# A change to a kernel

A Trainium2 kernel in raw Bass. Each change is traced through the code before it is run; then its result is given, and at the end why.

## The inputs

From the reference program:

~~~python
kernel_name = 'mk_adaln_ffn_d1_seqx_r8_fa1f01'
~~~

The reference program's inputs, by name, type and shape:

~~~text
x: float32 [128, 32, 512]
cond_128: float32 [128, 128]
L0_cond_W0: float32 [128, 128]
L0_cond_b0: float32 [128]
L0_cond_W1: float32 [128, 128]
L0_cond_b1: float32 [128]
L0_cond_W2: float32 [128, 8]
L0_cond_b2: float32 [8]
L0_cond_weight: float32 [8, 32, 32, 1]
L0_cond_bias_k: float32 [8, 32]
L0_ffn_W_base: float32 [512, 512]
L0_ffn_gate_W: float32 [8, 512]
L0_ffn_A: float32 [8, 8, 512]
L0_ffn_B: float32 [8, 512, 8]
~~~

## The kernel

This version passes the check below.

~~~python
import concourse.bass as bass
from concourse import mybir
from contextlib import ExitStack
def adaln_moe_ffn_kernel(nc, x, cond, w0, b0, w1, b1, w2, b2, mix_w, mix_b, w_base, gate_w, lora_a, lora_b, out):
    f32, f32r = mybir.dt.float32, mybir.dt.float32r
    ALU = mybir.AluOpType
    ACT = mybir.ActivationFunctionType
    AX = mybir.AxisListType
    P = 128
    BATCH, CH, D = x.shape
    K = mix_w.shape[0]
    E, R, _ = lora_a.shape
    ER = E * R
    GA = ER + E
    SPT = P // CH
    TILES = BATCH // SPT
    C = D // P
    SLOTS = 4
    GROUPS = TILES // SLOTS
    QUAD = 32
    PARTS = P // QUAD
    HALF = D // 2
    WIDE = D + GA
    LOW = -3.0e38
    PER_ROUND = 8
    ROUNDS = CH // PER_ROUND
    x_tiles = x.rearrange("(t s) c d -> t (s c) d", s=SPT)
    out_tiles = out.rearrange("(t s) c d -> t (s c) d", s=SPT)
    ctx = ExitStack()
    with ctx:
        def sb(name, shape, dt=f32):
            return ctx.enter_context(nc.sbuf_tensor(name, shape, dt))
        def sem(name):
            return ctx.enter_context(nc.semaphore(name))
        ident = sb("ident", [P, P])
        ones = sb("ones", [P, P])
        ones_r = sb("ones_r", [P, P], f32r)
        cond_sb = sb("cond_sb", [P, P])
        condT = sb("condT", [P, P])
        w0_sb = sb("w0_sb", [P, P])
        w1_sb = sb("w1_sb", [P, P])
        w2_sb = sb("w2_sb", [P, K])
        b0_col = sb("b0_col", [P, 1])
        b1_col = sb("b1_col", [P, 1])
        b2_row = sb("b2_row", [1, K])
        h1T = sb("h1T", [P, P])
        h2T = sb("h2T", [P, P])
        att_max = sb("att_max", [P, 1])
        att_neg = sb("att_neg", [P, 1])
        att_exp = sb("att_exp", [P, K])
        att_sum = sb("att_sum", [P, 1])
        att_inv = sb("att_inv", [P, 1])
        att = sb("att", [P, K])
        att_parts = sb("att_parts", [P, PARTS, QUAD])
        attT = sb("attT", [P, BATCH], f32r)
        mix_raw = sb("mix_raw", [P, CH + 1, CH])
        mix_parts = sb("mix_parts", [P, CH + 1, CH])
        mix_reps = sb("mix_reps", [P, CH + 1, SPT, CH], f32r)
        warm = sb("warm", [P, 1])
        agg_bd = sb("agg_bd", [P, TILES, SPT, CH])
        agg_b = sb("agg_b", [P, TILES])
        w_nat = sb("w_nat", [P, C, D])
        wT_hi = sb("wT_hi", [P, C, WIDE], f32r)
        wT_lo = sb("wT_lo", [P, C, WIDE], f32r)
        ga_nat = sb("ga_nat", [GA, D])
        b_nat = sb("b_nat", [P, C, ER])
        b_twice = sb("b_twice", [P, C, 2, ER])
        bT_hi = sb("bT_hi", [P, D], f32r)
        bT_lo = sb("bT_lo", [P, D], f32r)
        w_sum = sb("w_sum", [P, D])
        ga_sum = sb("ga_sum", [P, GA])
        x_sb = sb("x_sb", [P, SLOTS, D])
        xb = sb("xb", [P, SLOTS, D])
        xb_part = sb("xb_part", [P, 2, D])
        y_hi = sb("y_hi", [P, 2, C, P], f32r)
        y_lo = sb("y_lo", [P, 2, C, P], f32r)
        ga = sb("ga", [P, GA + 6])
        top8 = sb("top8", [P, 8])
        taken = sb("taken", [P, 8])
        rest = sb("rest", [P, E + 6])
        chosen = sb("chosen", [P, E])
        gap = sb("gap", [P, 2, E])
        gap_exp = sb("gap_exp", [P, 2, E])
        gate = sb("gate", [P, E])
        gate_total = sb("gate_total", [P, 1])
        gate_inv = sb("gate_inv", [P, 1])
        hs = sb("hs", [P, ER])
        hs_parts = sb("hs_parts", [P, 2, 2, ER])
        hsT = sb("hsT", [P, 2, P], f32r)
        o_sb = sb("o_sb", [P, SLOTS, D])
        ps = ctx.enter_context(nc.psum_tensor("ps", [P, 8, 512], f32))
        YT, HT, OA, OB = 0, 2, 4, 6
        ident_ready, ones_ready = sem("ident_ready"), sem("ones_ready")
        raw_zeroed, bd_zeroed, warm_ready = sem("raw_zeroed"), sem("bd_zeroed"), sem("warm_ready")
        fill_step = sem("fill_step")
        cond_in, w0_in, w1_in, w2_in = sem("cond_in"), sem("w0_in"), sem("w1_in"), sem("w2_in")
        b0_in, b1_in, b2_in = sem("b0_in"), sem("b1_in"), sem("b2_in")
        mix_in, ga_in, b_in = sem("mix_in"), sem("ga_in"), sem("b_in")
        w_in = [sem(f"w_in{a}") for a in range(C)]
        mix_hi_ready, mix_parted, mix_ready = sem("mix_hi_ready"), sem("mix_parted"), sem("mix_ready")
        condT_ps, condT_ready = sem("condT_ps"), sem("condT_ready")
        h_ps, h_ready = sem("h_ps"), sem("h_ready")
        logits_ps, att_step, att_exp_ready = sem("logits_ps"), sem("att_step"), sem("att_exp_ready")
        att_ready, attT_ps, attT_ready = sem("att_ready"), sem("attT_ps"), sem("attT_ready")
        wT_ps, w_hi_ready, w_lo_ready = sem("wT_ps"), sem("w_hi_ready"), sem("w_lo_ready")
        gaT_ps, ga_hi_ready, ga_lo_ready = sem("gaT_ps"), sem("ga_hi_ready"), sem("ga_lo_ready")
        b_copied, bT_ps, b_hi_ready, b_lo_ready = sem("b_copied"), sem("bT_ps"), sem("b_hi_ready"), sem("b_lo_ready")
        agg_ps, agg_ready, aggb_ready = sem("agg_ps"), sem("agg_ready"), sem("aggb_ready")
        aggb_ps = sem("aggb_ps")
        wsum_ps, wsum_ready, gasum_ps, gasum_ready = sem("wsum_ps"), sem("wsum_ready"), sem("gasum_ps"), sem("gasum_ready")
        x_in = [sem(f"x_in{k}") for k in range(SLOTS)]
        stored = [sem(f"stored{k}") for k in range(SLOTS)]
        mixed = sem("mixed")
        yhi_ready, ylo_ready = sem("yhi_ready"), sem("ylo_ready")
        ga_done = sem("ga_done")
        gate_step = sem("gate_step")
        gap_ready, gap_exp_ready = sem("gap_ready"), sem("gap_exp_ready")
        hs_ready, hsT_ps, hsT_ready = sem("hs_ready"), sem("hsT_ps"), sem("hsT_ready")
        lora_done, half_ready, out_ready = sem("lora_done"), sem("half_ready"), sem("out_ready")
        xb_step, xb_ready = sem("xb_step"), sem("xb_ready")
        hs_step = sem("hs_step")
        LINKS = 8
        block = ctx.enter_context(nc.Block())
        @block.sync
        def _(sp):
            sp.dma_start(cond_sb[:], cond).then_inc(cond_in, 16)
            sp.dma_start(w0_sb[:], w0).then_inc(w0_in, 16)
            sp.dma_start(w1_sb[:], w1).then_inc(w1_in, 16)
            sp.wait_ge(raw_zeroed, 1)
            for q in range(PARTS):
                rows = slice(q * QUAD, q * QUAD + K)
                sp.dma_start(mix_raw[rows, 0:CH, :], mix_w.rearrange("k o i a -> k o (i a)")).then_inc(mix_in, 16)
                sp.dma_start(mix_raw[rows, CH, :], mix_b).then_inc(mix_in, 16)
            sp.dma_start(w2_sb[:], w2).then_inc(w2_in, 16)
            for a in range(C):
                sp.dma_start(w_nat[:, a], w_base[a * P:(a + 1) * P, :]).then_inc(w_in[a], 16)
            for k in range(SLOTS):
                sp.dma_start(x_sb[:, k], x_tiles[k]).then_inc(x_in[k], 16)
            def step(t, k, first, last, turn):
                if not first:
                    sp.wait_ge(out_ready, t)
                    sp.dma_start(out_tiles[t - 1], o_sb[:, (k - 1) % SLOTS]).then_inc(stored[(k - 1) % SLOTS], 16)
                if not turn:
                    sp.wait_ge(mixed, t + 1)
                    sp.wait_ge(xb_ready, t + 1)
                    sp.dma_start(x_sb[:, k], x_tiles[t + SLOTS]).then_inc(x_in[k], 16)
            for k in range(SLOTS):
                step(k, k, k == 0, False, False)
            with sp.Fori(1, GROUPS - 1) as g:
                for k in range(SLOTS):
                    step(g * SLOTS + k, k, False, False, False)
            for k in range(SLOTS):
                step((GROUPS - 1) * SLOTS + k, k, False, k == SLOTS - 1, True)
            sp.wait_ge(out_ready, TILES)
            sp.dma_start(out_tiles[TILES - 1], o_sb[:, SLOTS - 1]).then_inc(stored[SLOTS - 1], 16)
            for k in range(SLOTS):
                sp.wait_ge(stored[k], 16 * GROUPS)
        @block.gpsimd
        def _(pool):
            nc.gpsimd.memset(ident[:], 0.0).then_inc(fill_step, 1)
            pool.dma_start(b0_col[:], b0.rearrange("(p a) -> p a", a=1)).then_inc(b0_in, 16)
            pool.wait_ge(fill_step, 1)
            nc.gpsimd.affine_select(out=ident[:], in_=ident[:], compare_op=ALU.not_equal, fill=1.0, base=0,
                                    pattern=[[-1, P]], channel_multiplier=1).then_inc(ident_ready, 1)
            pool.dma_start(b1_col[:], b1.rearrange("(p a) -> p a", a=1)).then_inc(b1_in, 16)
            pool.dma_start(b2_row[:], b2.rearrange("(a k) -> a k", a=1)).then_inc(b2_in, 16)
            nc.gpsimd.memset(ones[:], 1.0).then_inc(ones_ready, 1)
            nc.gpsimd.memset(att_parts[:], 0.0).then_inc(ones_ready, 1)
            nc.gpsimd.memset(ones_r[:].bitcast(f32), 1.0).then_inc(ones_ready, 1)
            pool.dma_start(ga_nat[0:ER, :], lora_a.rearrange("e r d -> (e r) d")).then_inc(ga_in, 16)
            pool.dma_start(ga_nat[ER:GA, :], gate_w).then_inc(ga_in, 16)
            half = TILES // 2
            nc.gpsimd.memset(agg_bd[:, half:TILES], 0.0).then_inc(bd_zeroed, 1)
            for a in range(C):
                pool.dma_start(b_nat[:, a].rearrange("p (e r) -> p e r", e=E),
                               lora_b.rearrange("e (a p) r -> a p e r", p=P)[a]).then_inc(b_in, 16)
            nc.gpsimd.memset(ga[:], LOW).then_inc(ones_ready, 1)
            nc.gpsimd.memset(taken[:], LOW).then_inc(ones_ready, 1)
            pool.wait_ge(b_in, 16 * C)
            nc.gpsimd.tensor_copy(b_twice[:, :, 0], b_nat[:]).then_inc(b_copied, 1)
            nc.gpsimd.tensor_copy(b_twice[:, :, 1], b_nat[:]).then_inc(b_copied, 1)
            pool.wait_ge(wsum_ready, 1)
            pool.wait_ge(aggb_ready, SPT)
            def step(t, k, turn, peeled):
                pool.wait_ge(x_in[k], 16 * turn + 16)
                nc.gpsimd.tensor_tensor(xb_part[:, k % 2], w_sum[:],
                                        agg_b[:, bass.ds(t, 1)].to_broadcast([P, D]), ALU.mult).then_inc(xb_step, 1)
                pool.wait_ge(xb_step, t + 1)
                if not peeled:
                    pool.wait_ge(out_ready, t - SLOTS + 1)
                nc.gpsimd.tensor_tensor(xb[:, k], xb_part[:, k % 2], x_sb[:, k], ALU.add).then_inc(xb_ready, 1)
            for k in range(SLOTS):
                step(k, k, 0, True)
            with pool.Fori(1, GROUPS) as g:
                for k in range(SLOTS):
                    step(g * SLOTS + k, k, g, False)
        @block.scalar
        def _(act):
            act.wait_ge(warm_ready, 1)
            nc.scalar.activation(warm[:], warm[:], ACT.Gelu)
            def w_hi(a):
                act.wait_ge(wT_ps, a + 1)
                nc.scalar.activation(wT_hi[:, :, a * P:(a + 1) * P], ps[:, 2 + a % 2, :].rearrange("p (c n) -> p c n", c=C),
                                     ACT.Copy).then_inc(w_hi_ready, 1)
            def agg(r):
                bank = 4 + 2 * (r % 2)
                act.wait_ge(agg_ps, r + 1)
                for s in range(SPT):
                    rows = slice(s * CH, (s + 1) * CH)
                    src = ps[rows, bank:bank + 2, :].rearrange("p a n -> p (a n)") \
                        .rearrange("p (o t s) -> p s t o", s=SPT, t=TILES)[:, s]
                    nc.scalar.copy(agg_bd[rows, :, s, r * PER_ROUND:(r + 1) * PER_ROUND], src).then_inc(agg_ready, 1)
            act.wait_ge(h_ps, 1)
            act.wait_ge(b0_in, 16)
            nc.scalar.activation(h1T[:], ps[:, 0, P:2 * P], ACT.Gelu, bias=b0_col[:]).then_inc(h_ready, 1)
            act.wait_ge(h_ps, 2)
            act.wait_ge(b1_in, 16)
            nc.scalar.activation(h2T[:], ps[:, 0, 2 * P:3 * P], ACT.Gelu, bias=b1_col[:]).then_inc(h_ready, 1)
            act.wait_ge(att_step, 2)
            nc.scalar.activation(att_exp[:], ps[:, 0, 3 * P:3 * P + K], ACT.Exp, bias=att_neg[:],
                                 accum_out=att_sum[:]).then_inc(att_exp_ready, 1)
            w_hi(0)
            w_hi(1)
            act.wait_ge(gaT_ps, 1)
            nc.scalar.activation(wT_hi[:, :, D:WIDE], ps[:, 1, 0:C * GA].rearrange("p (c n) -> p c n", c=C),
                                 ACT.Copy).then_inc(ga_hi_ready, 1)
            act.wait_ge(bd_zeroed, 2)
            agg(0)
            w_hi(2)
            agg(1)
            w_hi(3)
            agg(2)
            agg(3)
            act.wait_ge(bT_ps, 1)
            nc.scalar.activation(bT_hi[:], ps[:, 2, :], ACT.Copy).then_inc(b_hi_ready, 1)
            act.wait_ge(gasum_ps, 1)
            nc.scalar.activation(ga_sum[:], ps[:, 3, 0:GA], ACT.Copy).then_inc(gasum_ready, 1)
            def yhi(t, k):
                act.wait_ge(mixed, t + 1)
                nc.scalar.activation(y_hi[:, k % 2], ps[:, YT + k % 2, :].rearrange("p (c n) -> p c n", c=C),
                                     ACT.Copy).then_inc(yhi_ready, 1)
            def copy_hsT(t, k):
                act.wait_ge(hsT_ps, t + 1)
                nc.scalar.activation(hsT[:, k % 2], ps[:, HT, 0:P], ACT.Copy, scale=2.0).then_inc(hsT_ready, 1)
            yhi(0, 0)
            yhi(1, 1)
            act.wait_ge(wsum_ps, 1)
            nc.scalar.activation(w_sum[:], ps[:, 3, :], ACT.Copy).then_inc(wsum_ready, 1)
            def step(t, k, first, last):
                if not first:
                    copy_hsT(t - 1, (k - 1) % SLOTS)
                act.wait_ge(gap_ready, t + 1)
                nc.scalar.activation(gap_exp[:, k % 2], gap[:, k % 2], ACT.Exp).then_inc(gap_exp_ready, 1)
                if not last:
                    yhi(t + 2, k)
            for k in range(SLOTS):
                step(k, k, k == 0, False)
            with act.Fori(1, GROUPS - 1) as g:
                for k in range(SLOTS):
                    step(g * SLOTS + k, k, False, False)
            for k in range(SLOTS):
                step((GROUPS - 1) * SLOTS + k, k, False, k >= SLOTS - 2)
            copy_hsT(TILES - 1, SLOTS - 1)
        @block.vector
        def _(dve):
            nc.vector.memset(warm[:], 0.0).then_inc(warm_ready, 1)
            nc.vector.memset(mix_raw[:], 0.0).then_inc(raw_zeroed, 1)
            half = TILES // 2
            nc.vector.memset(agg_bd[:, 0:half // 2], 0.0)
            dve.wait_ge(condT_ps, 1)
            nc.vector.tensor_copy(condT[:], ps[:, 0, 0:P]).then_inc(condT_ready, 1)
            nc.vector.memset(agg_bd[:, half // 2:half], 0.0).then_inc(bd_zeroed, 1)
            def w_lo(a):
                dve.wait_ge(w_hi_ready, a + 1)
                cols = slice(a * P, (a + 1) * P)
                nc.vector.tensor_tensor(wT_lo[:, :, cols], ps[:, 2 + a % 2, :].rearrange("p (c n) -> p c n", c=C),
                                        wT_hi[:, :, cols].bitcast(f32), ALU.subtract).then_inc(w_lo_ready, 1)
            dve.wait_ge(mix_in, 16 * 2 * PARTS)
            nc.vector.tensor_copy(mix_parts[:].bitcast(f32r), mix_raw[:]).then_inc(mix_hi_ready, 1)
            dve.wait_ge(mix_hi_ready, 1)
            los = slice(P // 2, P)
            nc.vector.tensor_tensor(mix_parts[los], mix_raw[los], mix_parts[los], ALU.subtract).then_inc(mix_parted, 1)
            dve.wait_ge(logits_ps, 1)
            nc.vector.reduce_max(att_max[:], ps[:, 0, 3 * P:3 * P + K], AX.X).then_inc(att_step, 1)
            dve.wait_ge(att_step, 1)
            nc.vector.tensor_scalar(att_neg[:], att_max[:], -1.0, None, ALU.mult).then_inc(att_step, 1)
            dve.wait_ge(mix_parted, 1)
            reps = mix_parts[:].rearrange("p (o a) i -> p o a i", a=1).to_broadcast([P, CH + 1, SPT, CH])
            nc.vector.tensor_copy(mix_reps[:, 0:CH // 2], reps[:, 0:CH // 2]).then_inc(mix_ready, 1)
            dve.wait_ge(att_exp_ready, 1)
            nc.vector.reciprocal(att_inv[:], att_sum[:]).then_inc(att_step, 1)
            dve.wait_ge(att_step, 3)
            nc.vector.tensor_scalar(att[:], att_exp[:], att_inv[:], None, ALU.mult).then_inc(att_step, 1)
            dve.wait_ge(att_step, 4)
            dve.wait_ge(ones_ready, 2)
            pairs = att_parts[:].rearrange("p (a h) n -> p a h n", h=2)
            twice = att[:].rearrange("p (a n) -> p a n", a=1).to_broadcast([P, 2, K])
            nc.vector.tensor_copy(pairs[:, :, 0, 0:K].bitcast(f32r), twice).then_inc(att_step, 1)
            dve.wait_ge(att_step, 5)
            nc.vector.tensor_tensor(pairs[:, :, 1, 0:K], twice, pairs[:, :, 0, 0:K], ALU.subtract).then_inc(att_ready, 1)
            dve.wait_ge(attT_ps, 1)
            nc.vector.tensor_copy(attT[:], ps[:, 0, 0:BATCH]).then_inc(attT_ready, 1)
            nc.vector.tensor_copy(mix_reps[:, CH // 2:CH + 1], reps[:, CH // 2:CH + 1]).then_inc(mix_ready, 1)
            w_lo(0)
            w_lo(1)
            dve.wait_ge(ga_hi_ready, 1)
            nc.vector.tensor_tensor(wT_lo[:, :, D:WIDE], ps[:, 1, 0:C * GA].rearrange("p (c n) -> p c n", c=C),
                                    wT_hi[:, :, D:WIDE].bitcast(f32), ALU.subtract).then_inc(ga_lo_ready, 1)
            w_lo(2)
            w_lo(3)
            dve.wait_ge(aggb_ps, 1)
            for s in range(SPT):
                rows = slice(s * CH, (s + 1) * CH)
                nc.vector.tensor_copy(agg_b[rows, :], ps[rows, 0, 256:256 + BATCH]
                                      .rearrange("p (t s) -> p s t", s=SPT)[:, s]).then_inc(aggb_ready, 1)
            dve.wait_ge(b_hi_ready, 1)
            nc.vector.tensor_tensor(bT_lo[:], ps[:, 2, :], bT_hi[:].bitcast(f32), ALU.subtract).then_inc(b_lo_ready, 1)
            dve.wait_ge(gasum_ready, 1)
            dve.wait_ge(ones_ready, 5)
            dve.wait_ge(aggb_ready, SPT)
            def ylo(t, k):
                dve.wait_ge(yhi_ready, t + 1)
                nc.vector.tensor_tensor(y_lo[:, k % 2], ps[:, YT + k % 2, :].rearrange("p (c n) -> p c n", c=C),
                                        y_hi[:, k % 2].bitcast(f32), ALU.subtract).then_inc(ylo_ready, 1)
            def link(ins, t, n):
                ins.then_inc(gate_step, 1)
                dve.wait_ge(gate_step, LINKS * t + n)
            def choose(t, k):
                bank, gp = OB + k % 2, k % 2
                scalar = agg_b[:, bass.ds(t, 1)]
                dve.wait_ge(ga_done, t + 1)
                link(nc.vector.scalar_tensor_tensor(
                    out=ga[:, ER:GA], in0=ga_sum[:, ER:GA], scalar=scalar,
                    in1=ps[:, bank, HALF + ER:HALF + GA], op0=ALU.mult, op1=ALU.add), t, 1)
                nc.vector.scalar_tensor_tensor(
                    out=ga[:, 0:ER], in0=ga_sum[:, 0:ER], scalar=scalar,
                    in1=ps[:, bank, HALF:HALF + ER], op0=ALU.mult, op1=ALU.add).then_inc(gate_step, 1)
                link(nc.vector.max(top8[:], ga[:, ER:GA]), t, 3)
                link(nc.vector.tensor_copy(taken[:, 0:2], top8[:, 0:2]), t, 4)
                nc.vector.tensor_scalar(gap[:, gp], ga[:, ER:GA], top8[:, 0:1], None, ALU.subtract).then_inc(gap_ready, 1)
                link(nc.vector.match_replace(rest[:], taken[:], ga[:, ER:GA + 6], LOW), t, 5)
                nc.vector.tensor_tensor(chosen[:], rest[:, 0:E], ga[:, ER:GA], ALU.not_equal).then_inc(gate_step, 1)
            def scale(t, k):
                gp = k % 2
                dve.wait_ge(gate_step, LINKS * t + 6)
                dve.wait_ge(gap_exp_ready, t + 1)
                link(nc.vector.scalar_tensor_tensor(out=gate[:], in0=gap_exp[:, gp], scalar=1.0, in1=chosen[:],
                                                    op0=ALU.mult, op1=ALU.mult, accum_out=gate_total[:]), t, 7)
                link(nc.vector.reciprocal(gate_inv[:], gate_total[:]), t, 8)
                nc.vector.scalar_tensor_tensor(
                    out=hs[:].rearrange("p (e r) -> p e r", e=E), in0=ga[:, 0:ER].rearrange("p (e r) -> p e r", e=E),
                    scalar=gate_inv[:], in1=gate[:].rearrange("p (e a) -> p e a", a=1).to_broadcast([P, E, R]),
                    op0=ALU.mult, op1=ALU.mult).then_inc(hs_step, 1)
                dve.wait_ge(hs_step, 2 * t + 1)
                nc.vector.tensor_copy(hs_parts[:, gp, 0].bitcast(f32r), hs[:]).then_inc(hs_step, 1)
                dve.wait_ge(hs_step, 2 * t + 2)
                nc.vector.tensor_tensor(hs_parts[:, gp, 1], hs[:], hs_parts[:, gp, 0], ALU.subtract).then_inc(hs_ready, 1)
            def finish(t, k, turn, peeled):
                dve.wait_ge(lora_done, t + 1)
                dve.wait_ge(xb_ready, t + 1)
                if not peeled:
                    dve.wait_ge(stored[k], 16 * turn)
                nc.vector.tensor_tensor(o_sb[:, k, HALF:D], ps[:, OB + k % 2, 0:HALF], xb[:, k, HALF:D],
                                        ALU.add).then_inc(half_ready, 1)
                nc.vector.tensor_tensor(o_sb[:, k, 0:HALF], ps[:, OA + k % 2, 0:HALF], xb[:, k, 0:HALF],
                                        ALU.add).then_inc(out_ready, 1)
            ylo(0, 0)
            ylo(1, 1)
            def step(t, k, turn, first, last, peeled):
                choose(t, k)
                if not first:
                    back = 1 if k == 0 else 0
                    finish(t - 1, (k - 1) % SLOTS, turn - back, peeled)
                scale(t, k)
                if not last:
                    ylo(t + 2, k)
            for k in range(SLOTS):
                step(k, k, 0, k == 0, False, True)
            for k in range(SLOTS):
                step(SLOTS + k, k, 1, False, False, k == 0)
            with dve.Fori(2, GROUPS - 1) as g:
                for k in range(SLOTS):
                    step(g * SLOTS + k, k, g, False, False, False)
            for k in range(SLOTS):
                step((GROUPS - 1) * SLOTS + k, k, GROUPS - 1, False, k >= SLOTS - 2, False)
            finish(TILES - 1, SLOTS - 1, GROUPS - 1, False)
        @block.tensor
        def _(pe):
            def turn_w(a):
                pe.wait_ge(w_in[a], 16)
                if a >= 2:
                    pe.wait_ge(w_lo_ready, a - 1)
                for c in range(C):
                    last = nc.tensor.transpose(ps[:, 2 + a % 2, c * P:(c + 1) * P], w_nat[:, a, c * P:(c + 1) * P],
                                               ident[:])
                last.then_inc(wT_ps, 1)
            pe.wait_ge(ident_ready, 1)
            pe.wait_ge(cond_in, 16)
            nc.tensor.transpose(ps[:, 0, 0:P], cond_sb[:], ident[:]).then_inc(condT_ps, 1)
            pe.wait_ge(condT_ready, 1)
            pe.wait_ge(w0_in, 16)
            nc.tensor.matmul(ps[:, 0, P:2 * P], w0_sb[:], condT[:], start=True, stop=True).then_inc(h_ps, 1)
            pe.wait_ge(h_ready, 1)
            pe.wait_ge(w1_in, 16)
            nc.tensor.matmul(ps[:, 0, 2 * P:3 * P], w1_sb[:], h1T[:], start=True, stop=True).then_inc(h_ps, 1)
            pe.wait_ge(h_ready, 2)
            pe.wait_ge(w2_in, 16)
            pe.wait_ge(b2_in, 16)
            pe.wait_ge(ones_ready, 1)
            nc.tensor.matmul(ps[:, 0, 3 * P:3 * P + K], h2T[:], w2_sb[:], start=True, stop=False)
            nc.tensor.matmul(ps[:, 0, 3 * P:3 * P + K], ones[0:1, :], b2_row[:], start=False, stop=True).then_inc(logits_ps, 1)
            turn_w(0)
            turn_w(1)
            pe.wait_ge(att_ready, 1)
            nc.tensor.transpose(ps[:, 0, 0:BATCH], att_parts[:].rearrange("p a n -> p (a n)"), ident[:]).then_inc(attT_ps, 1)
            pe.wait_ge(ga_in, 32)
            for c in range(C):
                last = nc.tensor.transpose(ps[:, 1, c * GA:(c + 1) * GA], ga_nat[:, c * P:(c + 1) * P],
                                           ident[0:GA, 0:GA])
            last.then_inc(gaT_ps, 1)
            pe.wait_ge(attT_ready, 1)
            def kernels(o):
                return mix_reps[:, o].rearrange("p s i -> p (s i)")
            def agg(r):
                bank = 4 + 2 * (r % 2)
                if r >= 2:
                    pe.wait_ge(agg_ready, SPT * (r - 1))
                for n in range(PER_ROUND):
                    at = (n % (PER_ROUND // 2)) * BATCH
                    last = nc.tensor.matmul(ps[:, bank + n // (PER_ROUND // 2), at:at + BATCH],
                                            kernels(r * PER_ROUND + n), attT[:], start=True, stop=True)
                last.then_inc(agg_ps, 1)
            pe.wait_ge(mix_ready, 1)
            agg(0)
            agg(1)
            turn_w(2)
            pe.wait_ge(mix_ready, 2)
            agg(2)
            turn_w(3)
            agg(3)
            nc.tensor.matmul(ps[:, 0, 256:256 + BATCH], kernels(CH), attT[:], start=True, stop=True).then_inc(aggb_ps, 1)
            pe.wait_ge(b_copied, 2)
            pe.wait_ge(w_lo_ready, C)
            for a in range(C):
                last = nc.tensor.transpose(ps[:, 2, a * P:(a + 1) * P], b_twice[:, a].rearrange("p h n -> p (h n)"), ident[:])
            last.then_inc(bT_ps, 1)
            pe.wait_ge(ga_lo_ready, 1)
            for c in range(C):
                nc.tensor.matmul(ps[:, 3, 0:GA], ones_r[:], wT_hi[:, c, D:WIDE], start=(c == 0), stop=False)
                last = nc.tensor.matmul(ps[:, 3, 0:GA], ones_r[:], wT_lo[:, c, D:WIDE], start=False, stop=(c == C - 1))
            last.then_inc(gasum_ps, 1)
            def mix(t, k, turn):
                pe.wait_ge(x_in[k], 16 * turn + 16)
                rhs = agg_bd[:].rearrange("p t s o -> p t (s o)")[:, bass.ds(t, 1), :].rearrange("p t n -> p (t n)")
                for c in range(C):
                    last = nc.tensor.matmul(ps[:, YT + k % 2, c * P:(c + 1) * P], x_sb[:, k, c * P:(c + 1) * P],
                                            rhs, start=True, stop=True)
                last.then_inc(mixed, 1)
            def base(t, k, out, cols):
                for c in range(C):
                    hi, lo = y_hi[:, k % 2, c], y_lo[:, k % 2, c]
                    nc.tensor.matmul(out, hi, wT_hi[:, c, cols], start=(c == 0), stop=False)
                    nc.tensor.matmul(out, hi, wT_lo[:, c, cols], start=False, stop=False)
                    last = nc.tensor.matmul(out, lo, wT_hi[:, c, cols], start=False, stop=(c == C - 1))
                return last
            def lora(t, k):
                pe.wait_ge(hsT_ready, t + 1)
                for bank, cols in ((OB, slice(HALF, D)), (OA, slice(0, HALF))):
                    out = ps[:, bank + k % 2, 0:HALF]
                    nc.tensor.matmul(out, hsT[:, k % 2], bT_hi[:, cols], start=False, stop=False, skip_group_check=True)
                    last = nc.tensor.matmul(out, hsT[:, k % 2], bT_lo[:, cols], start=False, stop=True,
                                            skip_group_check=True)
                last.then_inc(lora_done, 1)
            def turn_hs(t, k):
                pe.wait_ge(hs_ready, t + 1)
                nc.tensor.transpose(ps[:, HT, 0:P], hs_parts[:, k % 2].rearrange("p h n -> p (h n)"),
                                    ident[:]).then_inc(hsT_ps, 1)
            def step(t, k, turn, first, last, peeled):
                pe.wait_ge(yhi_ready, t + 1)
                pe.wait_ge(ylo_ready, t + 1)
                if not peeled:
                    pe.wait_ge(half_ready, t - 1)
                base(t, k, ps[:, OB + k % 2, 0:HALF + GA], slice(HALF, WIDE)).then_inc(ga_done, 1)
                if not first:
                    turn_hs(t - 1, (k - 1) % SLOTS)
                if not peeled:
                    pe.wait_ge(out_ready, t - 1)
                base(t, k, ps[:, OA + k % 2, 0:HALF], slice(0, HALF))
                if not first:
                    lora(t - 1, (k - 1) % SLOTS)
                if not last:
                    mix(t + 2, (k + 2) % SLOTS, turn + (1 if k >= SLOTS - 2 else 0))
            pe.wait_ge(agg_ready, SPT * ROUNDS)
            pe.wait_ge(aggb_ready, SPT)
            mix(0, 0, 0)
            mix(1, 1, 0)
            pe.wait_ge(gasum_ready, 1)
            for c in range(C):
                nc.tensor.matmul(ps[:, 3, :], ones_r[:], wT_hi[:, c, 0:D], start=(c == 0), stop=False)
                last = nc.tensor.matmul(ps[:, 3, :], ones_r[:], wT_lo[:, c, 0:D], start=False, stop=(c == C - 1))
            last.then_inc(wsum_ps, 1)
            pe.wait_ge(b_lo_ready, 1)
            for k in range(SLOTS):
                step(k, k, 0, k == 0, False, k < 2)
            with pe.Fori(1, GROUPS - 1) as g:
                for k in range(SLOTS):
                    step(g * SLOTS + k, k, g, False, False, False)
            for k in range(SLOTS):
                step((GROUPS - 1) * SLOTS + k, k, GROUPS - 1, False, k >= SLOTS - 2, False)
            turn_hs(TILES - 1, SLOTS - 1)
            lora(TILES - 1, SLOTS - 1)
_INS = ["x", "cond_128", "L0_cond_W0", "L0_cond_b0", "L0_cond_W1", "L0_cond_b1", "L0_cond_W2", "L0_cond_b2",
        "L0_cond_weight", "L0_cond_bias_k", "L0_ffn_W_base", "L0_ffn_gate_W", "L0_ffn_A", "L0_ffn_B"]
def kernel(**inputs):
    import numpy as _np
    import concourse.bacc as _bacc
    from concourse import mybir as _mybir
    from concourse.bass_utils import run_bass_kernel_spmd as _run
    nc = _bacc.Bacc("TRN2", target_bir_lowering=False, num_devices=1)
    arrays, args = {}, []
    for name in _INS:
        a = _np.ascontiguousarray(inputs[name])
        arrays[f"in_{name}_dram"] = a
        args.append(nc.dram_tensor(f"in_{name}_dram", a.shape, _mybir.dt.from_np(a.dtype), kind="ExternalInput").ap())
    args.append(nc.dram_tensor("out_dram", inputs["x"].shape, _mybir.dt.float32, kind="ExternalOutput").ap())
    adaln_moe_ffn_kernel(nc, *args)
    r = _run(nc, [arrays], core_ids=[0])
    return r.results[0]["out_dram"]
~~~

## The check

Each version is built for the chip and then run in the instruction-level simulator with its race detector on. The run must end, and the outputs must be finite and agree with the reference within bounds. A version can fail by a data race, a semaphore race, a deadlock, NaN or inf, wrong values, a read of memory that it has not written, or a refusal by the build. The simulator fills memory that was never written with NaN and refuses most reads of bytes that still belong to an earlier tile.

## Change 1, to the kernel above

~~~diff
--- before.py
+++ after.py
@@ -22,8 +22,8 @@
     HALF = D // 2
     WIDE = D + GA
     LOW = -3.0e38
-    PER_ROUND = 8
-    ROUNDS = CH // PER_ROUND
+    OPB = P // CH
+    BLOCKS = CH // OPB
     x_tiles = x.rearrange("(t s) c d -> t (s c) d", s=SPT)
     out_tiles = out.rearrange("(t s) c d -> t (s c) d", s=SPT)
     ctx = ExitStack()
@@ -54,8 +54,8 @@
         att_parts = sb("att_parts", [P, PARTS, QUAD])
         attT = sb("attT", [P, BATCH], f32r)
         mix_raw = sb("mix_raw", [P, CH + 1, CH])
-        mix_parts = sb("mix_parts", [P, CH + 1, CH])
-        mix_reps = sb("mix_reps", [P, CH + 1, SPT, CH], f32r)
+        mix_parts = sb("mix_parts", [P, CH + 1, CH], f32r)
+        agg_nat = sb("agg_nat", [P, CH + 1, CH])
         warm = sb("warm", [P, 1])
         agg_bd = sb("agg_bd", [P, TILES, SPT, CH])
         agg_b = sb("agg_b", [P, TILES])
@@ -94,10 +94,10 @@
         raw_zeroed, bd_zeroed, warm_ready = sem("raw_zeroed"), sem("bd_zeroed"), sem("warm_ready")
         fill_step = sem("fill_step")
         cond_in, w0_in, w1_in, w2_in = sem("cond_in"), sem("w0_in"), sem("w1_in"), sem("w2_in")
-        b0_in, b1_in, b2_in = sem("b0_in"), sem("b1_in"), sem("b2_in")
+        mixb_in, b0_in, b1_in, b2_in = sem("mixb_in"), sem("b0_in"), sem("b1_in"), sem("b2_in")
         mix_in, ga_in, b_in = sem("mix_in"), sem("ga_in"), sem("b_in")
         w_in = [sem(f"w_in{a}") for a in range(C)]
-        mix_hi_ready, mix_parted, mix_ready = sem("mix_hi_ready"), sem("mix_parted"), sem("mix_ready")
+        mix_hi_ready, mix_parted, mixb_ready = sem("mix_hi_ready"), sem("mix_parted"), sem("mixb_ready")
         condT_ps, condT_ready = sem("condT_ps"), sem("condT_ready")
         h_ps, h_ready = sem("h_ps"), sem("h_ready")
         logits_ps, att_step, att_exp_ready = sem("logits_ps"), sem("att_step"), sem("att_exp_ready")
@@ -105,8 +105,9 @@
         wT_ps, w_hi_ready, w_lo_ready = sem("wT_ps"), sem("w_hi_ready"), sem("w_lo_ready")
         gaT_ps, ga_hi_ready, ga_lo_ready = sem("gaT_ps"), sem("ga_hi_ready"), sem("ga_lo_ready")
         b_copied, bT_ps, b_hi_ready, b_lo_ready = sem("b_copied"), sem("bT_ps"), sem("b_hi_ready"), sem("b_lo_ready")
-        agg_ps, agg_ready, aggb_ready = sem("agg_ps"), sem("agg_ready"), sem("aggb_ready")
-        aggb_ps = sem("aggb_ps")
+        nat_ps, nat_by_act, nat_by_dve = sem("nat_ps"), sem("nat_by_act"), sem("nat_by_dve")
+        aggT_ps, agg_by_act, agg_by_dve = sem("aggT_ps"), sem("agg_by_act"), sem("agg_by_dve")
+        aggb_ps, aggb_ready = sem("aggb_ps"), sem("aggb_ready")
         wsum_ps, wsum_ready, gasum_ps, gasum_ready = sem("wsum_ps"), sem("wsum_ready"), sem("gasum_ps"), sem("gasum_ready")
         x_in = [sem(f"x_in{k}") for k in range(SLOTS)]
         stored = [sem(f"stored{k}") for k in range(SLOTS)]
@@ -126,14 +127,18 @@
             sp.dma_start(cond_sb[:], cond).then_inc(cond_in, 16)
             sp.dma_start(w0_sb[:], w0).then_inc(w0_in, 16)
             sp.dma_start(w1_sb[:], w1).then_inc(w1_in, 16)
+            sp.dma_start(w2_sb[:], w2).then_inc(w2_in, 16)
             sp.wait_ge(raw_zeroed, 1)
             for q in range(PARTS):
                 rows = slice(q * QUAD, q * QUAD + K)
                 sp.dma_start(mix_raw[rows, 0:CH, :], mix_w.rearrange("k o i a -> k o (i a)")).then_inc(mix_in, 16)
-                sp.dma_start(mix_raw[rows, CH, :], mix_b).then_inc(mix_in, 16)
-            sp.dma_start(w2_sb[:], w2).then_inc(w2_in, 16)
             for a in range(C):
                 sp.dma_start(w_nat[:, a], w_base[a * P:(a + 1) * P, :]).then_inc(w_in[a], 16)
+            for q in range(PARTS):
+                sp.dma_start(mix_raw[q * QUAD:q * QUAD + K, CH, :], mix_b).then_inc(mixb_in, 16)
+            for a in range(C):
+                sp.dma_start(b_nat[:, a].rearrange("p (e r) -> p e r", e=E),
+                             lora_b.rearrange("e (a p) r -> a p e r", p=P)[a]).then_inc(b_in, 16)
             for k in range(SLOTS):
                 sp.dma_start(x_sb[:, k], x_tiles[k]).then_inc(x_in[k], 16)
             def step(t, k, first, last, turn):
@@ -171,9 +176,13 @@
             pool.dma_start(ga_nat[ER:GA, :], gate_w).then_inc(ga_in, 16)
             half = TILES // 2
             nc.gpsimd.memset(agg_bd[:, half:TILES], 0.0).then_inc(bd_zeroed, 1)
-            for a in range(C):
-                pool.dma_start(b_nat[:, a].rearrange("p (e r) -> p e r", e=E),
-                               lora_b.rearrange("e (a p) r -> a p e r", p=P)[a]).then_inc(b_in, 16)
+            pool.wait_ge(mixb_in, 16 * PARTS)
+            nc.gpsimd.tensor_copy(mix_parts[:, CH], mix_raw[:, CH]).then_inc(fill_step, 1)
+            pool.wait_ge(fill_step, 2)
+            los = slice(P // 2, P)
+            nc.gpsimd.tensor_tensor(mix_parts[los, CH], mix_raw[los, CH], mix_parts[los, CH].bitcast(f32),
+                                    ALU.subtract).then_inc(mixb_ready, 1)
+            pool.wait_ge(mixb_ready, 1)
             nc.gpsimd.memset(ga[:], LOW).then_inc(ones_ready, 1)
             nc.gpsimd.memset(taken[:], LOW).then_inc(ones_ready, 1)
             pool.wait_ge(b_in, 16 * C)
@@ -194,6 +203,12 @@
             with pool.Fori(1, GROUPS) as g:
                 for k in range(SLOTS):
                     step(g * SLOTS + k, k, g, False)
+        def agg_pieces(o):
+            for s in range(SPT):
+                src = ps[o * CH:(o + 1) * CH, 6:8, :].rearrange("p a n -> p (a n)") \
+                    .rearrange("p (j t s) -> p s t j", s=SPT, t=TILES)[:, s]
+                dst = agg_bd[s * CH:(s + 1) * CH, :, s, :].rearrange("p t (j o) -> p o t j", o=OPB)[:, o]
+                yield dst, src
         @block.scalar
         def _(act):
             act.wait_ge(warm_ready, 1)
@@ -202,14 +217,6 @@
                 act.wait_ge(wT_ps, a + 1)
                 nc.scalar.activation(wT_hi[:, :, a * P:(a + 1) * P], ps[:, 2 + a % 2, :].rearrange("p (c n) -> p c n", c=C),
                                      ACT.Copy).then_inc(w_hi_ready, 1)
-            def agg(r):
-                bank = 4 + 2 * (r % 2)
-                act.wait_ge(agg_ps, r + 1)
-                for s in range(SPT):
-                    rows = slice(s * CH, (s + 1) * CH)
-                    src = ps[rows, bank:bank + 2, :].rearrange("p a n -> p (a n)") \
-                        .rearrange("p (o t s) -> p s t o", s=SPT, t=TILES)[:, s]
-                    nc.scalar.copy(agg_bd[rows, :, s, r * PER_ROUND:(r + 1) * PER_ROUND], src).then_inc(agg_ready, 1)
             act.wait_ge(h_ps, 1)
             act.wait_ge(b0_in, 16)
             nc.scalar.activation(h1T[:], ps[:, 0, P:2 * P], ACT.Gelu, bias=b0_col[:]).then_inc(h_ready, 1)
@@ -221,16 +228,18 @@
                                  accum_out=att_sum[:]).then_inc(att_exp_ready, 1)
             w_hi(0)
             w_hi(1)
+            act.wait_ge(nat_ps, 1)
+            nc.scalar.copy(agg_nat[:, 0:CH // 2].rearrange("p o i -> p (o i)"), ps[:, 4, :]).then_inc(nat_by_act, 1)
             act.wait_ge(gaT_ps, 1)
             nc.scalar.activation(wT_hi[:, :, D:WIDE], ps[:, 1, 0:C * GA].rearrange("p (c n) -> p c n", c=C),
                                  ACT.Copy).then_inc(ga_hi_ready, 1)
             act.wait_ge(bd_zeroed, 2)
-            agg(0)
+            act.wait_ge(aggT_ps, 1)
+            for o in (2, 3):
+                for dst, src in agg_pieces(o):
+                    nc.scalar.copy(dst, src).then_inc(agg_by_act, 1)
             w_hi(2)
-            agg(1)
             w_hi(3)
-            agg(2)
-            agg(3)
             act.wait_ge(bT_ps, 1)
             nc.scalar.activation(bT_hi[:], ps[:, 2, :], ACT.Copy).then_inc(b_hi_ready, 1)
             act.wait_ge(gasum_ps, 1)
@@ -275,18 +284,16 @@
                 cols = slice(a * P, (a + 1) * P)
                 nc.vector.tensor_tensor(wT_lo[:, :, cols], ps[:, 2 + a % 2, :].rearrange("p (c n) -> p c n", c=C),
                                         wT_hi[:, :, cols].bitcast(f32), ALU.subtract).then_inc(w_lo_ready, 1)
-            dve.wait_ge(mix_in, 16 * 2 * PARTS)
-            nc.vector.tensor_copy(mix_parts[:].bitcast(f32r), mix_raw[:]).then_inc(mix_hi_ready, 1)
+            dve.wait_ge(mix_in, 16 * PARTS)
+            nc.vector.tensor_copy(mix_parts[:, 0:CH], mix_raw[:, 0:CH]).then_inc(mix_hi_ready, 1)
             dve.wait_ge(mix_hi_ready, 1)
             los = slice(P // 2, P)
-            nc.vector.tensor_tensor(mix_parts[los], mix_raw[los], mix_parts[los], ALU.subtract).then_inc(mix_parted, 1)
+            nc.vector.tensor_tensor(mix_parts[los, 0:CH], mix_raw[los, 0:CH], mix_parts[los, 0:CH].bitcast(f32),
+                                    ALU.subtract).then_inc(mix_parted, 1)
             dve.wait_ge(logits_ps, 1)
             nc.vector.reduce_max(att_max[:], ps[:, 0, 3 * P:3 * P + K], AX.X).then_inc(att_step, 1)
             dve.wait_ge(att_step, 1)
             nc.vector.tensor_scalar(att_neg[:], att_max[:], -1.0, None, ALU.mult).then_inc(att_step, 1)
-            dve.wait_ge(mix_parted, 1)
-            reps = mix_parts[:].rearrange("p (o a) i -> p o a i", a=1).to_broadcast([P, CH + 1, SPT, CH])
-            nc.vector.tensor_copy(mix_reps[:, 0:CH // 2], reps[:, 0:CH // 2]).then_inc(mix_ready, 1)
             dve.wait_ge(att_exp_ready, 1)
             nc.vector.reciprocal(att_inv[:], att_sum[:]).then_inc(att_step, 1)
             dve.wait_ge(att_step, 3)
@@ -300,19 +307,25 @@
             nc.vector.tensor_tensor(pairs[:, :, 1, 0:K], twice, pairs[:, :, 0, 0:K], ALU.subtract).then_inc(att_ready, 1)
             dve.wait_ge(attT_ps, 1)
             nc.vector.tensor_copy(attT[:], ps[:, 0, 0:BATCH]).then_inc(attT_ready, 1)
-            nc.vector.tensor_copy(mix_reps[:, CH // 2:CH + 1], reps[:, CH // 2:CH + 1]).then_inc(mix_ready, 1)
             w_lo(0)
+            dve.wait_ge(nat_ps, 2)
+            nc.vector.tensor_copy(agg_nat[:, CH // 2:CH + 1].rearrange("p o i -> p (o i)"),
+                                  ps[:, 5:7, :].rearrange("p a n -> p (a n)")[:, 0:CH * (CH // 2 + 1)]).then_inc(nat_by_dve, 1)
             w_lo(1)
             dve.wait_ge(ga_hi_ready, 1)
             nc.vector.tensor_tensor(wT_lo[:, :, D:WIDE], ps[:, 1, 0:C * GA].rearrange("p (c n) -> p c n", c=C),
                                     wT_hi[:, :, D:WIDE].bitcast(f32), ALU.subtract).then_inc(ga_lo_ready, 1)
+            dve.wait_ge(bd_zeroed, 2)
+            dve.wait_ge(aggT_ps, 1)
+            for o in (0, 1):
+                for dst, src in agg_pieces(o):
+                    nc.vector.tensor_copy(dst, src).then_inc(agg_by_dve, 1)
+            dve.wait_ge(aggb_ps, 1)
+            for s in range(SPT):
+                nc.vector.tensor_copy(agg_b[s * CH:(s + 1) * CH, :], ps[0:CH, 0, 256:256 + BATCH]
+                                      .rearrange("p (t s) -> p s t", s=SPT)[:, s]).then_inc(aggb_ready, 1)
             w_lo(2)
             w_lo(3)
-            dve.wait_ge(aggb_ps, 1)
-            for s in range(SPT):
-                rows = slice(s * CH, (s + 1) * CH)
-                nc.vector.tensor_copy(agg_b[rows, :], ps[rows, 0, 256:256 + BATCH]
-                                      .rearrange("p (t s) -> p s t", s=SPT)[:, s]).then_inc(aggb_ready, 1)
             dve.wait_ge(b_hi_ready, 1)
             nc.vector.tensor_tensor(bT_lo[:], ps[:, 2, :], bT_hi[:].bitcast(f32), ALU.subtract).then_inc(b_lo_ready, 1)
             dve.wait_ge(gasum_ready, 1)
@@ -413,32 +426,29 @@
             turn_w(1)
             pe.wait_ge(att_ready, 1)
             nc.tensor.transpose(ps[:, 0, 0:BATCH], att_parts[:].rearrange("p a n -> p (a n)"), ident[:]).then_inc(attT_ps, 1)
+            pe.wait_ge(attT_ready, 1)
+            pe.wait_ge(mix_parted, 1)
+            half = CH // 2
+            nc.tensor.matmul(ps[:, 4, :], attT[:], mix_parts[:, 0:half].rearrange("p o i -> p (o i)"),
+                             start=True, stop=True).then_inc(nat_ps, 1)
+            nc.tensor.matmul(ps[:, 5, :], attT[:], mix_parts[:, half:CH].rearrange("p o i -> p (o i)"),
+                             start=True, stop=True)
+            pe.wait_ge(mixb_ready, 1)
+            nc.tensor.matmul(ps[:, 6, 0:CH], attT[:], mix_parts[:, CH], start=True, stop=True).then_inc(nat_ps, 1)
             pe.wait_ge(ga_in, 32)
             for c in range(C):
                 last = nc.tensor.transpose(ps[:, 1, c * GA:(c + 1) * GA], ga_nat[:, c * P:(c + 1) * P],
                                            ident[0:GA, 0:GA])
             last.then_inc(gaT_ps, 1)
-            pe.wait_ge(attT_ready, 1)
-            def kernels(o):
-                return mix_reps[:, o].rearrange("p s i -> p (s i)")
-            def agg(r):
-                bank = 4 + 2 * (r % 2)
-                if r >= 2:
-                    pe.wait_ge(agg_ready, SPT * (r - 1))
-                for n in range(PER_ROUND):
-                    at = (n % (PER_ROUND // 2)) * BATCH
-                    last = nc.tensor.matmul(ps[:, bank + n // (PER_ROUND // 2), at:at + BATCH],
-                                            kernels(r * PER_ROUND + n), attT[:], start=True, stop=True)
-                last.then_inc(agg_ps, 1)
-            pe.wait_ge(mix_ready, 1)
-            agg(0)
-            agg(1)
+            pe.wait_ge(nat_by_act, 1)
+            pe.wait_ge(nat_by_dve, 1)
+            for j in range(BLOCKS):
+                last = nc.tensor.transpose(ps[:, 6 + j // 4, (j % 4) * P:(j % 4 + 1) * P],
+                                           agg_nat[:, j * OPB:(j + 1) * OPB].rearrange("p o i -> p (o i)"), ident[:])
+            last.then_inc(aggT_ps, 1)
+            nc.tensor.transpose(ps[0:CH, 0, 256:256 + BATCH], agg_nat[:, CH], ident[:]).then_inc(aggb_ps, 1)
             turn_w(2)
-            pe.wait_ge(mix_ready, 2)
-            agg(2)
             turn_w(3)
-            agg(3)
-            nc.tensor.matmul(ps[:, 0, 256:256 + BATCH], kernels(CH), attT[:], start=True, stop=True).then_inc(aggb_ps, 1)
             pe.wait_ge(b_copied, 2)
             pe.wait_ge(w_lo_ready, C)
             for a in range(C):
@@ -490,7 +500,8 @@
                     lora(t - 1, (k - 1) % SLOTS)
                 if not last:
                     mix(t + 2, (k + 2) % SLOTS, turn + (1 if k >= SLOTS - 2 else 0))
-            pe.wait_ge(agg_ready, SPT * ROUNDS)
+            pe.wait_ge(agg_by_act, 2 * SPT)
+            pe.wait_ge(agg_by_dve, 2 * SPT)
             pe.wait_ge(aggb_ready, SPT)
             mix(0, 0, 0)
             mix(1, 1, 0)
~~~

### Trace

1. Hunks, in order.
- Constants: `OPB = P // CH`, `BLOCKS = CH // OPB` replace `PER_ROUND` and `ROUNDS`.
- Buffers: `mix_parts` becomes f32r, `mix_reps` goes, and `agg_nat` [P, CH+1, CH] f32 is new.
- Semaphores: `mixb_in`, `mixb_ready`, `nat_ps`, `nat_by_act`, `nat_by_dve`, `aggT_ps`, `agg_by_act`, `agg_by_dve` are new.
- SP: `w2` moves up, the `mix_b` loads move to `mixb_in`, and the `b_nat` loads move here from Pool.
- Pool: hi/lo split of `mix_parts[:, CH]`.
- `agg_pieces(o)`: reads banks 6:8, writes `agg_bd`.
- ScalarE: copies bank 4 into `agg_nat`, then pieces o = 2, 3.
- VectorE: splits `0:CH` only, copies banks 5:7 into `agg_nat`, then pieces o = 0, 1 and `agg_b` from `ps[0:CH, 0]`.
- TensorE: three matmuls into banks 4, 5 and 6, eight transposes into banks 6 and 7, one into bank 0, and new waits before `mix`.

2. Shapes. `cond_sb` is [128,128], so BATCH = 128. The old code runs `agg(0..3)` with 8 per round, so CH = 32 and SPT = 4. Then TILES = 32, OPB = 4, BLOCKS = 8. `w_hi(0..3)` gives C = 4 and D = 512.

3. DMA counts. `mix_in` gets PARTS = 4 DMAs, total 64, and VectorE waits `16 * PARTS`, the full count. `mixb_in` also totals 64 and Pool waits 64. `b_in` totals 16·4, with Pool's `wait_ge(b_in, 16 * C)` unchanged. The `mix_b` loads come after `sp.wait_ge(raw_zeroed, 1)` on the same sequencer, so the memset has finished before they are issued. Every wait is for the full total.

4. Pool split. `fill_step` is 1 after the `ident` memset and 2 after the copy. `pool.wait_ge(fill_step, 2)` follows the earlier wait for 1, so no other increment can meet it. The subtract's three operands all start at partition 64. Pool writes column CH of `mix_parts` and VectorE writes `0:CH`, which are disjoint bytes. Are Pool's reads of the zeroed rows of `mix_raw` ordered after VectorE's memset? The chain is memset → `raw_zeroed` → SP issue → `mixb_in` → Pool, so yes. Is `mix_parts[:, CH]` as an f32r destination legal on GpSimd? It is a 4-byte SBUF operand, but the Trainium skill does not say whether a Pool compute op may write float32r. This stays open as a build risk.

5. Natural matmuls. `attT` [128, 128] is stationary and `mix_parts[:, 0:16]` gives 512 moving columns, exactly one bank. Both operands are f32r. The waits `attT_ready`, `mix_parted` and `mixb_ready` cover all inputs. `nat_ps` reaches 1 on bank 4 and 2 on bank 6. The bank 5 matmul carries no increment. The Trainium skill, "PSUM — Partial Sum Buffer", states that matmuls start and complete in program order, so `nat_ps ≥ 2` covers bank 5. Banks 4–6 have no earlier user.

6. Evacuation. ScalarE reads bank 4 at `nat_ps ≥ 1` while TensorE may still write banks 5 and 6, which are different banks. VectorE reads `0:32·17 = 544` columns: 512 of bank 5 and 32 of bank 6, all written. `agg_nat` rows 0:16 and 16:33 are disjoint, and together they are complete before TensorE passes `nat_by_act` and `nat_by_dve`. Those waits also free bank 6 for transposes j = 0..3.

7. Transpose layout. Block j takes `agg_nat[:, 4j:4j+4]` as (o i), 128 columns. Output partition is o·32 + i and output column is j·128 + b.
- j = 0 lands in bank 6, columns 0:128.
- j = 4 lands in bank 7, columns 0:128.
- j = 7 lands in bank 7, columns 384:512.

The source split "(j t s)" has 8·32·4 = 1024 columns, with b = t·4 + s. The destination "(j o)" gives channel 4j + o at partition s·32 + i. For o = 2, s = 1, t = 5, j = 3, the value is sample 21, output channel 14, stored at `agg_bd[32+i, 5, 1, 14]`. The old layout had partition (s i) and free (t, s, o), which matches. For the bias, `ps[0:32, 0, 256 + b]` holds bias[b, p], and `agg_b[s·32 + p, t]` takes b = 4t + s, the old meaning.

8. Two engines read banks 6 and 7 together. ScalarE reads partitions 64:128 and VectorE reads 0:64, both after `aggT_ps ≥ 1`. Does this collide? The same PSUM page states that two engines collide on one bank × quadrant, reads included, and that different quadrants of one bank ran clean. Quadrants {2,3} and {0,1} are disjoint. A checker that guards whole banks would object, and the printed lines do not show its granularity.

9. The two engines write `agg_bd` in the same partitions with stride 4: ScalarE channels ≡ 2, 3 and VectorE ≡ 0, 1. The address ranges interleave but no element is shared. Both wait `bd_zeroed ≥ 2`, the total of Pool's and VectorE's increments. VectorE's first memset carries no increment of its own, and only the second one increments. The Vector queue is FIFO, the `condT` copy lies between them, and the increment fires on the later memset's completion, so the first is covered through that chain. Each copy moves 32 partitions from start 32·o to start 32·s, both quadrant-aligned, with one PSUM input. The Trainium skill does not say that the input and output start partitions of a copy must match. This is a second open build point.

10. Bank 0. The bias transpose writes columns 256:384. The earlier readers are ScalarE's h2T Gelu, covered by `h_ready ≥ 2`; the exp, covered via `att_exp_ready` → `att_ready`; and the `attT` copy, covered by `attT_ready`. VectorE reads after `aggb_ps`. `mix(0)` reuses bank 0 only after `pe.wait_ge(aggb_ready, SPT)`.

11. Removed waits. `agg_ready` guarded banks 4–7 before the main loop. Now `agg_by_act ≥ 8` and `agg_by_dve ≥ 8` (2 values of o × 4) guard banks 6 and 7 and `agg_bd`. `nat_by_act` and `nat_by_dve` guard banks 4 and 5. Bank 1 is free for `mix(1)` through `ga_lo_ready`. `turn_w(2)` and `turn_w(3)` keep their `w_lo_ready ≥ 1` and `≥ 2` waits.

12. Cycles. TensorE runs turn_w(0,1), attT, nat, gaT, aggT, aggb, turn_w(2,3). ScalarE needs `wT_ps` 1 and 2, then `nat_ps` 1, `gaT_ps`, `aggT_ps`, `wT_ps` 3 and 4, the same order. `nat_by_act` precedes its `gaT_ps` wait. VectorE runs w_lo(0), nat, w_lo(1), ga, pieces, aggb, w_lo(2,3), and `nat_by_dve` needs only `w_hi_ready` 1 and `nat_ps` 2. Pool's `mixb_ready` needs only SP loads that wait on `raw_zeroed`. `ones_ready` 1–3 are posted before Pool blocks. No cycle forms.

13. Forecast. No certain fault appeared: counts, layouts and bank hand-overs close. The open points are the f32r write on GpSimd, the partition-shifting copies, and the concurrent reads of banks 6 and 7. The riskiest new access is that shared read, closed by the slice `ps[o * CH:(o + 1) * CH, 6:8, :]` with o = 2, 3 on ScalarE and o = 0, 1 on VectorE, which keeps the engines in separate quadrants. The version is expected to pass.

Verdict before the run: it passes the check (chance of passing: 62 in 100).

### Result

The version passed the check.

## Why change 1 passed

A near version failed with a data race:

~~~text
PsumBankConflict: PSUM bank conflict (core 0): Activation READ(ps) and the earlier DVE READ(ps) both use PSUM bank 6, partitions 0-31, and nothing orders them: the earlier instruction is DVE instruction #23 and engine Activation is only synchronized with DVE instructions through #16.
Prior Instruction I-467 : DVE TensorCopy out=[dt.float32@agg_bd_set+131104:[[4096, 32], [128, 32], [4, 8]]] in=[dt.float32@ps_set+3073:[[4096, 32], [4, 32], [128, 8]]]  update:S[agg_by_dve]++1
Current Instruction I-315 : ACT TensorCopy wait:S[aggT_ps]>=1 out=[dt.float32@agg_bd_set+262208:[[4096, 32], [128, 32], [4, 8]]] in=[dt.float32@ps_set+3074:[[4096, 32], [4, 32], [128, 8]]]  update:S[agg_by_act]++1
~~~

From that version to this one:

~~~diff
--- before.py
+++ after.py
@@ -204,10 +204,9 @@
                 for k in range(SLOTS):
                     step(g * SLOTS + k, k, g, False)
-        def agg_pieces(s):
-            rows = slice(s * CH, (s + 1) * CH)
-            for o in range(OPB):
+        def agg_pieces(o):
+            for s in range(SPT):
                 src = ps[o * CH:(o + 1) * CH, 6:8, :].rearrange("p a n -> p (a n)") \
                     .rearrange("p (j t s) -> p s t j", s=SPT, t=TILES)[:, s]
-                dst = agg_bd[rows, :, s, :].rearrange("p t (j o) -> p o t j", o=OPB)[:, o]
+                dst = agg_bd[s * CH:(s + 1) * CH, :, s, :].rearrange("p t (j o) -> p o t j", o=OPB)[:, o]
                 yield dst, src
         @block.scalar
@@ -237,6 +236,6 @@
             act.wait_ge(bd_zeroed, 2)
             act.wait_ge(aggT_ps, 1)
-            for s in (2, 3):
-                for dst, src in agg_pieces(s):
+            for o in (2, 3):
+                for dst, src in agg_pieces(o):
                     nc.scalar.copy(dst, src).then_inc(agg_by_act, 1)
             w_hi(2)
@@ -319,6 +318,6 @@
             dve.wait_ge(bd_zeroed, 2)
             dve.wait_ge(aggT_ps, 1)
-            for s in (0, 1):
-                for dst, src in agg_pieces(s):
+            for o in (0, 1):
+                for dst, src in agg_pieces(o):
                     nc.vector.tensor_copy(dst, src).then_inc(agg_by_dve, 1)
             dve.wait_ge(aggb_ps, 1)
@@ -502,6 +501,6 @@
                 if not last:
                     mix(t + 2, (k + 2) % SLOTS, turn + (1 if k >= SLOTS - 2 else 0))
-            pe.wait_ge(agg_by_act, BLOCKS)
-            pe.wait_ge(agg_by_dve, BLOCKS)
+            pe.wait_ge(agg_by_act, 2 * SPT)
+            pe.wait_ge(agg_by_dve, 2 * SPT)
             pe.wait_ge(aggb_ready, SPT)
             mix(0, 0, 0)
~~~

The weakest place is the evacuation of banks 6 and 7. ScalarE and VectorE both start after `aggT_ps` reaches 1, and no semaphore orders one against the other. The deciding rule comes from the Trainium skill, "PSUM — Partial Sum Buffer": two engines on one bank × 32-partition quadrant collide, even when both only read different columns, while different quadrants of one bank ran clean. The message applies the same granularity: "bank 6, partitions 0-31".

The near version split the work by `s` and looped `for o in range(OPB)` inside, so each engine walked all four quadrants of `ps[o * CH:(o + 1) * CH, 6:8, :]`. I-467 (DVE) reads `ps_set+3073`, which is bank 6 (6·512 = 3072) with s = 1, o = 0. I-315 (ACT) reads `ps_set+3074`, with s = 2, o = 0. The columns are disjoint, the quadrant is the same, and I-315 waits only on `aggT_ps`.

The passing version reads the same slice but makes `o` the argument. `for o in (2, 3)` keeps ScalarE on partitions 64:128, and `for o in (0, 1)` keeps VectorE on 0:64. The reads remain unordered, and the quadrant split protects them. The engines now write interleaved, distinct channels of `agg_bd`. Neither version was run on the chip.

The trace in hindsight. Step 8 decided it: the readers use disjoint quadrants, and the near version's message shows the checker naming partitions 0-31.

Step 10's "The earlier readers are" lists three, but bank 0 has six. The `condT` copy, h1T Gelu and `reduce_max` are missing, covered by `condT_ready`, `h_ready` and `att_step` → `att_ready`.

Step 12's "`nat_by_dve` needs only `w_hi_ready` 1 and `nat_ps` 2" omits earlier VectorE waits such as `mix_in`, `logits_ps`, `att_exp_ready` and `attT_ps`; no cycle follows. Its "`ones_ready` 1–3 are posted before Pool blocks" passes over the earlier `pool.wait_ge(fill_step, 1)`, which waits only on Pool's own memset.

Step 9's cover for the first `agg_bd` memset inferred completion from queue order.

The result settles, for build and simulator only, the GpSimd f32r write, the partition-shifting copies and the shared bank reads; the chip was not run.

To carry over. When ScalarE and VectorE share the evacuation of one PSUM bank with no wait between them, list the source partitions each engine reads over its whole loop. The split has to fall on 32-partition quadrants, since a split by columns still collides.
